# A change to a kernel

A Trainium2 kernel in raw Bass. Each change is traced through the code before it is run; then its result is given, and at the end why.

## The inputs

The reference program's inputs, by name, type and shape:

~~~text
x: float32 [32, 128, 512]
ctx_512: float32 [32, 128, 128]
g_xattn: float32 [1]
g_ffn: float32 [1]
L0_ffn_Wg1: float32 [8, 512]
L0_ffn_Wg2: float32 [8, 8]
L0_ffn_Wup: float32 [8, 256, 512]
L0_ffn_bup: float32 [8, 256]
L0_ffn_Wdown: float32 [8, 512, 256]
L0_ffn_bdown: float32 [8, 512]
~~~

## The kernel

This version passes the check below. Parts that the changes do not touch are left out, as marked.

~~~python
import concourse.bass as bass
from concourse import mybir
from contextlib import ExitStack
F32 = mybir.dt.float32
F32R = mybir.dt.float32r
BF16 = mybir.dt.bfloat16
I32 = mybir.dt.int32
U32 = mybir.dt.uint32
ALU = mybir.AluOpType
ACT = mybir.ActivationFunctionType
X_AXIS = mybir.AxisListType.X
P = 128
B, S, D = 32, 128, 512
KV, G, HD = 8, 4, 16
H = KV * G
E, HE = 8, 256
DC, HC = D // P, HE // P
PARTS = 6
QROWS = PARTS * HD
# ... lines 20 to 23 left out
REGION = P + B * S
TILES = 2 * B * S // P + E - 1
ROWS = E * REGION
WCHUNK = 512
WCOLS = E * (DC * HE + HC * D)
DOWN0 = E * DC * HE
EPS = 1e-5
# ... lines 31 to 38 stand in the diff
    return not isinstance(b, int) or 0 <= b < n
def turned(k, b):
# ... lines 41 to 43 left out
def wait(eng, sem, value):
    if not isinstance(value, int) or value > 0:
        eng.wait_ge(sem, value)
def pipeline(eng, step, steps, first, last, unroll):
    for s in range(first):
        step(s, s % unroll)
    with eng.Fori(0, (last - first) // unroll) as i:
        for u in range(unroll):
            step(i * unroll + (first + u), (first + u) % unroll)
    for s in range(last, steps):
        step(s, s % unroll)
def tile_pipeline(eng, step):
    first, unroll = 8, 16
    last = first + (TILES - first) // unroll * unroll
    for s in range(first):
        step(s, s % unroll, s == 0)
    with eng.Fori(0, (last - first) // unroll) as i:
        for u in range(unroll):
            step(i * unroll + (first + u), u, u == 0)
# ... lines 63 to 83 stand in the diff
        gates = sb("gates", [P, 2], F32)
        gates_raw = sb("gates_raw", [P, 2], F32)
        p12 = ExitStack()
# ... lines 87 to 93 stand in the diff
        c_in = [sb(f"c_in{i}", [P, P], F32, p1) for i in range(2)]
        q_nat = [sb(f"q_nat{i}", [P, H * 4 * HD], BF16, p1) for i in range(2)]
# ... lines 96 to 101 left out
        x_res = [sb(f"x_res{i}", [P, D], F32, p1) for i in range(2)]
        z_t = sb("z_t", [P, D], F32, p1)
# ... lines 104 to 107 left out
        before = sb("before", [P, P], BF16, p1)
# ... lines 109 to 116 left out
        mv_o = sb("mv_o", [P, 2], F32, p1)
        ve_o = sb("ve_o", [P, 1], F32, p1)
        rs_o = sb("rs_o", [P, 1], F32, p1)
        minus_half = sb("minus_half", [P, 1], F32, p1)
        eps = sb("eps", [P, 1], F32, p1)
        rden = sb("rden", [P, G * 4], F32, p1)
        th_sb = sb("th_sb", [E, S], F32, p1)
# ... lines 124 to 130 stand in the diff
        pos = sb("pos", [P, E], F32, p1)
# ... lines 132 to 145 stand in the diff
        t_sb = [sb(f"t_sb{i}", [P, HE], F32, p2) for i in range(2)]
# ... lines 147 to 153 stand in the diff
        row0 = sb("row0", [P, E], F32, p2)
        past = sb("past", [P, TILES * E], F32, p2)
        pastw = sb("pastw", [P, TILES * E], F32, p2)
        tile_e = sb("tile_e", [P, TILES], F32, p2)
        tile_r = sb("tile_r", [P, TILES], F32, p2)
        tab_e = sb("tab_e", [P, TILES], I32, p2)
        tab_r = sb("tab_r", [P, TILES], I32, p2)
        upto = sb("upto", [P, E * E], F32, p2)
        upton = sb("upton", [P, E * E], F32, p2)
# ... lines 163 to 180 stand in the diff
        const_dma = sem("const_dma")
        gate_ready = sem("gate_ready")
# ... lines 183 to 197 left out
        rden_done, att_done, res_done = (sem(n) for n in ("rden_done", "att_done", "res_done"))
        res_stored = [sem(f"res_stored{i}") for i in range(2)]
# ... lines 200 to 226 stand in the diff
        def ring2(b, p, per=16):
# ... lines 228 to 239 stand in the diff
                b, p = s - O_LOAD, (u - O_LOAD) % 2
                if valid(b):
                    wait(sp, q_lo, b - 1)
                    sp.dma_start(x_in[p][:, :], x_d[bass.ds(b, 1), :, :].rearrange("a s d -> (a s) d")).then_inc(x_loaded[p], 16)
# ... lines 244 to 250 left out
                if valid(b):
                    max_rows(b, p, 1)
                    wait(sp, z_done, b - 1)
                    wait(sp, res_stored[p], ring2(b - 2, p))
                    sp.dma_start(x_res[p][:, :], x_d[bass.ds(b, 1), :, :].rearrange("a s d -> (a s) d")).then_inc(res_loaded[p], 16)
                b, p = s - O_S, (u - O_S) % 2
                if valid(b):
# ... lines 258 to 269 stand in the diff
                sp.dma_start(dst[QROWS:QROWS + MROWS, MHALF * half:MHALF * (half + 1), :],
                             mt_sb[half][:, :]).then_inc(mrow[half], 16)
            pipeline(sp, step, STEPS, LOOP0, B, RING)
            for p in range(2):
                sp.wait_ge(res_stored[p], ring2(B - 2 + p, p))
            sp.drain().then_inc(phase1_over, 1)
            sp.wait_ge(phase1_over, 4)
            sp.wait_ge(scatter_over, 1)
# ... lines 278 to 319 stand in the diff
            def hold(i, n):
                wait(pool, held[i], n)
                g.tensor_tensor(tock[:, i:i + 1], tick[:, :], tick[:, :], ALU.mult).then_inc(held[i], 1)
            g.memset(ident_f[:, :], 0.0).then_inc(const_ready, 1)
            g.memset(ident_b[:, :], 0.0).then_inc(const_ready, 1)
            g.memset(before[:, :], 0.0).then_inc(const_ready, 1)
            g.memset(ones_b[:, :], 1.0).then_inc(const_ready, 1)
# ... lines 327 to 333 stand in the diff
                g.memset(nm_parts[i][:, :], 1.0).then_inc(const_ready, 1)
            g.iota(ebase[:, :], [[REGION, E]], base=P, channel_multiplier=0,
                   allow_small_or_imprecise_dtypes=True).then_inc(const_ready, 1)
            g.iota(run[:, :], [[REGION, E]], base=P, channel_multiplier=0,
                   allow_small_or_imprecise_dtypes=True).then_inc(const_ready, 1)
            g.iota(iota_t[:, :], [[1, TILES]], base=0, channel_multiplier=0,
# ... lines 340 to 346 stand in the diff
            g.affine_select(out=before[:, :], in_=before[:, :], compare_op=ALU.is_ge, fill=1.0, base=0,
                            pattern=[[-1, P]], channel_multiplier=1).then_inc(const_ready, 1)
            last = g.memset(v_aug[0][:, :].rearrange("p (k c) -> p k c", c=32)[:, :, HD:HD + 1], 1.0)
            for i in range(1, RING):
                last = g.memset(v_aug[i][:, :].rearrange("p (k c) -> p k c", c=32)[:, :, HD:HD + 1], 1.0)
            last.then_inc(const_ready, 1)
            def step(s, u):
                b0 = s - O_LOAD
                b1, p1_ = s - O_NORM, (u - O_NORM) % 2
                b5, p5_, q5 = s - O_OUT, (u - O_OUT) % 2, (u - O_OUT) % RING
                b8, q8 = s - O_SLOT, (u - O_SLOT) % RING
# ... lines 358 to 380 left out
                if valid(b1):
                    pool.wait_ge(k_mid, b1 + 1)
                    g.tensor_tensor(kn[:, :, 0, :], rem, kn[:, :, 1, :], ALU.subtract).then_inc(k_lo, 1)
                    pool.wait_ge(q_hi, b1 + 1)
                    g.tensor_tensor(xv, xv, qn[:, :, 1, :], ALU.subtract).then_inc(q_rem, 1)
# ... lines 386 to 392 stand in the diff
                if valid(b0):
                    pool.wait_ge(n_mv, b0 + 1)
                    wait(pool, n_done, b0)
                    g.tensor_tensor(ve_n[:, :], mv_n[:, 1:2], eps[:, :], ALU.add).then_inc(n_ve, 1)
                    pool.wait_ge(n_ve, b0 + 1)
                    g.tensor_tensor(rs_n[:, :], ve_n[:, :], minus_half[:, :], ALU.pow).then_inc(n_rs, 1)
                if valid(b5):
                    pool.wait_ge(o_mv, b5 + 1)
                    g.tensor_tensor(ve_o[:, :], mv_o[:, 1:2], eps[:, :], ALU.add).then_inc(o_ve, 1)
                    pool.wait_ge(o_ve, b5 + 1)
                    g.tensor_tensor(rs_o[:, :], ve_o[:, :], minus_half[:, :], ALU.pow).then_inc(o_rs, 1)
            pipeline(pool, step, STEPS, LOOP0, B, RING)
# ... lines 405 to 428 stand in the diff
            act.dma_start(gates_raw[:, 0:1], gx_d.rearrange("(a n) -> a n", a=1).to_broadcast([P, 1])).then_inc(const_dma, 16)
            act.dma_start(gates_raw[:, 1:2], gf_d.rearrange("(a n) -> a n", a=1).to_broadcast([P, 1])).then_inc(const_dma, 16)
# ... lines 431 to 437 stand in the diff
                b1, p1_, r1 = s - O_NORM, (u - O_NORM) % 2, (u - O_NORM) % RING
                b2, p2_ = s - O_QT, (u - O_QT) % 2
                b4 = s - O_ST
                b5 = s - O_OUT
                b6 = s - O_GATE
                for k in range(KV):
                    if valid(b4):
# ... lines 445 to 450 left out
                        a.activation(probs[:, k * G * S:(k + 1) * G * S], st_ps[k % 2][:, :], ACT.Exp,
                                     scale=HD ** -0.5).then_inc(exp_done, 1)
# ... lines 453 to 456 left out
                    if k not in TURN_DVE and valid(b2):
                        act.wait_ge(qt_done, b2 * KV + k + 1)
                        wait(act, st_done, (b2 - 2) * KV + k + 1)
                        a.activation(kq[p2_][0:QROWS, k * KQ:(k + 1) * KQ],
                                     qt_ps[k % 2][:, :].bitcast(BF16)[0:QROWS, 0:KQ], ACT.Copy).then_inc(qt_act, 1)
                    if k == 1 and valid(b5):
                        act.wait_ge(pv_done, 2 * b5 + 2)
# ... lines 464 to 471 stand in the diff
                    if k == 0 and valid(b1):
                        act.wait_ge(c_loaded[p1_], ring2(b1, p1_))
                        wait(act, qt_done, (b1 - 1) * KV)
                        kn = k_nat[p1_][:, :].rearrange("p (k j d) -> p k j d", j=PARTS, d=HD)
# ... lines 476 to 491 left out
                    if k == 6 and valid(b1):
                        wait(act, pv_done, 2 * (b1 - 3))
                        a.activation(v_aug[r1][:, :].rearrange("p (k c) -> p k c", c=32)[:, :, 0:HD],
                                     c_in[p1_][:, :].rearrange("p (k d) -> p k d", d=HD), ACT.Copy,
                                     scale=gates[:, 0:1]).then_inc(v_done, 1)
                    if k == 7 and valid(s):
# ... lines 498 to 529 stand in the diff
                          .rearrange("p (k c) -> p k c", c=G + 1)[:, :, 1:] for j in range(MROWS))
                cnt = 2 * b + half + 1
                if n == 0:
                    wait(dve, mt_done, cnt - 2)
# ... lines 534 to 542 left out
            def weights_sum(b, grp):
                o = bank_b[:, :].rearrange("p (g k c) -> p g k c", g=G, c=32)
                dve.wait_ge(on_done, 2 * b + grp + 1)
                v.reciprocal(rden[:, :].rearrange("p (g k) -> p g k", g=G), o[:, :, :, HD]).then_inc(rden_done, 1)
            def attend(b, q, grp):
# ... lines 548 to 556 stand in the diff
            def step(s, u):
                b0, p0_ = s - O_LOAD, (u - O_LOAD) % 2
                b1, p1_ = s - O_NORM, (u - O_NORM) % 2
                b2, p2_ = s - O_QT, (u - O_QT) % 2
                b3, p3_ = s - O_S, (u - O_S) % 2
# ... lines 562 to 568 stand in the diff
                        n = b3 * KV + k
                        dve.wait_ge(s_done, n + 1)
                        v.tensor_reduce(nmax[p3_][:, k * G:(k + 1) * G],
                                        s_ps[k % 2][:, :].rearrange("p (g t) -> p g t", g=G),
# ... lines 573 to 578 left out
                    if k == 0:
                        if valid(b7):
                            dve.wait_ge(lg_copied, b7 + 1)
                        if valid(b4):
# ... lines 583 to 589 stand in the diff
                        if valid(b8):
                            dve.wait_ge(pos_done, b8 + 1)
                            v.tensor_tensor_reduce(out=junk[:, 0:E], in0=m1[p8_][:, :], in1=pos[:, :], scale=1.0,
                                                   scalar=0.0, op0=ALU.mult, op1=ALU.add,
                                                   accum_out=slot_f[:, 0:1]).then_inc(slot_done, 1)
                            v.tensor_tensor_reduce(out=junk[:, E:2 * E], in0=m2[p8_][:, :], in1=pos[:, :], scale=1.0,
                                                   scalar=0.0, op0=ALU.mult, op1=ALU.add,
                                                   accum_out=slot_f[:, 1:2]).then_inc(slot_done, 1)
                    if k == 1:
                        if valid(b5):
                            weights_sum(b5, 0)
# ... lines 601 to 613 stand in the diff
                            dve.wait_ge(n_rs, b1 + 1)
                            v.tensor_scalar(x_in[p1_][:, :], x_in[p1_][:, :], mv_n[:, 0:1], rs_n[:, :], ALU.subtract,
# ... lines 616 to 631 stand in the diff
                    if k == 4:
# ... lines 633 to 679 left out
            def then(ins):
                step_of(ins)
                dve.wait_ge(tab_step, link[0])
# ... lines 683 to 696 left out
            pv_ = past[:, :].rearrange("p (t e) -> p t e", e=E)
            pw_ = pastw[:, :].rearrange("p (t e) -> p t e", e=E)
# ... lines 699 to 702 left out
            step_of(v.tensor_scalar(live[:, :], tile_e[:, :], float(E), None, ALU.is_lt))
            then(v.tensor_reduce(tile_r[:, :], pw_, X_AXIS, ALU.add))
            then(v.scalar_tensor_tensor(row_f[:, :], iota_t[:, :], float(P), tile_r[:, :], ALU.mult, ALU.add))
# ... lines 706 to 735 stand in the diff
                    wait(dve, up_done, t - 1)
                    v.tensor_tensor(zl[p][:, :], bank[p][:, :], zh[p][:, :].bitcast(F32),
                                    ALU.subtract).then_inc(zl_done, 1)
                t, p = s - 2, (u - 2) % 2
                if valid(t, TILES):
                    e = expert[0]
                    if isinstance(t, int) and t == 0:
                        dve.wait_ge(bup_loaded, 16)
                    dve.wait_ge(up_done, t + 1)
                    wait(dve, tanh_done, t - 1)
                    v.tensor_tensor(u_sb[p][:, :], bank[2 + p][:, 0:HE], bup[:, bass.ds(e * HE, HE)],
                                    ALU.add).then_inc(u_done, 1)
                    dve.wait_ge(tanh_done, t + 1)
# ... lines 749 to 780 stand in the diff
                b3, p3_ = s - O_S, (u - O_S) % 2
                b4, p4_, r4 = s - O_ST, (u - O_ST) % 2, (u - O_ST) % RING
                b5, r5 = s - O_OUT, (u - O_OUT) % RING
                b6, q6 = s - O_GATE, (u - O_GATE) % RING
                b7, p7_ = s - O_ROUTE, (u - O_ROUTE) % 2
                b8 = s - O_SLOT
                def weighted_sum(b, r, grp):
                    for j in range(4):
                        k = 4 * grp + j
                        last = t_.matmul(bank_a[32 * j:32 * j + 32, :], v_aug[r][:, 32 * k:32 * k + 32],
# ... lines 791 to 793 left out
                def rows_back(b, grp):
                    pe.wait_ge(o_copied, 2 * b + grp + 1)
                    for g_ in range(G):
                        last = t_.transpose(bank_b[:, P * g_:P * g_ + P], o_sb[:, S * g_:S * g_ + S], ident_f[:, :])
# ... lines 798 to 802 left out
                for k in range(KV):
                    if valid(b2):
# ... lines 805 to 811 left out
                        for g_ in range(G):
# ... lines 813 to 815 left out
                            last = t_.transpose(dst[4 * HD:QROWS, cols], q_nat[p2_][:, c0 + HD:c0 + 3 * HD],
                                                ident_b[:, :], tile_position=(0, 4 * HD))
                        last.then_inc(qt_done, 1)
                    if valid(b3):
# ... lines 820 to 823 left out
                        for g_ in range(G):
                            last = t_.matmul(s_ps[k % 2][:, P * g_:P * g_ + P],
# ... lines 826 to 870 left out
                    if k == 4 and valid(b6):
# ... lines 872 to 876 left out
                        for c in range(DC):
                            last = t_.matmul(bank_a[0:E, 0:S], wg1[:, c * E:(c + 1) * E], z_t[:, P * c:P * c + P],
# ... lines 879 to 918 left out
            pe.wait_ge(phase1_over, 4)
            pe.wait_ge(tab_done, 2)
            expert = [None, None]
            def tile_step(s, u, fresh):
# ... lines 923 to 931 stand in the diff
                t, p = s - 3, (u - 3) % 2
                if valid(t, TILES):
                    pe.wait_ge(h_done, t + 1)
                    for c in range(HC):
                        last = t_.transpose(bank[4 + p][:, P * c:P * c + P], h_sb[p][:, P * c:P * c + P], ident_f[:, :])
                    last.then_inc(ht_done, 1)
                t, p = s - 2, (u - 2) % 2
                if valid(t, TILES):
                    pe.wait_ge(zl_done, t + 1)
                    o = bank[2 + p][:, 0:HE]
                    for c in range(DC):
                        cols = bass.ds(expert[0] * (DC * HE) + c * HE, HE)
                        t_.matmul(o, zh[p][:, P * c:P * c + P], w_hi[:, cols], start=(c == 0), stop=False)
                        t_.matmul(o, zh[p][:, P * c:P * c + P], w_lo[:, cols], start=False, stop=False)
                        last = t_.matmul(o, zl[p][:, P * c:P * c + P], w_hi[:, cols], start=False, stop=(c == DC - 1))
                    last.then_inc(up_done, 1)
                t, p = s - 3, (u - 3) % 2
                if valid(t, TILES):
                    if fresh:
                        expert[1] = expert_of(pe, t)
                    wait(pe, y_done, t - 1)
                    pe.wait_ge(hl_done, t + 1)
                    for c in range(HC):
                        cols = bass.ds(expert[1] * (HC * D) + (DOWN0 + c * D), D)
                        o = bank[6 + p][:, :]
                        t_.matmul(o, hh[p][:, P * c:P * c + P], w_hi[:, cols], start=(c == 0), stop=False)
                        t_.matmul(o, hh[p][:, P * c:P * c + P], w_lo[:, cols], start=False, stop=False)
# ... lines 959 to 965 stand in the diff
    import concourse.bacc as bacc
    from concourse.bass_utils import run_bass_kernel_spmd
    wup, wdown = np.asarray(L0_ffn_Wup), np.asarray(L0_ffn_Wdown)
    up = wup.reshape(E, HE, DC, P).transpose(3, 0, 2, 1).reshape(P, DOWN0)
# ... lines 970 to 981 left out
    for name in _INS:
# ... lines 983 to 989 stand in the diff
~~~

## The check

Each version is built for the chip and then run in the instruction-level simulator with its race detector on. The run must end, and the outputs must be finite and agree with the reference within bounds. A version can fail by a data race, a semaphore race, a deadlock, NaN or inf, wrong values, a read of memory that it has not written, or a refusal by the build. The simulator fills memory that was never written with NaN and refuses most reads of bytes that still belong to an earlier tile.

## Change 1, to the kernel above

~~~diff
--- before.py
+++ after.py
@@ -31,8 +31,9 @@
 O_LOAD, O_NORM, O_QT, O_S, O_ST, O_OUT, O_GATE, O_ROUTE, O_SLOT = range(9)
 STEPS = B + O_SLOT
 LOOP0 = 12
-MIXLAG = 4
-MIXRING = 8
+ZROW = D + 4
+TOK, GAP, IDX = D, D + 1, D + 2
+ZRING = 8
 TURN_DVE = (0, 2, 4)
 RING = 4
 def valid(b, n=B):
@@ -63,21 +64,18 @@
     for s in range(last, TILES + 4):
         step(s, s % unroll, s == last)
 def block_kernel(nc, x_d, ctx_d, gx_d, gf_d, wg1_d, wg2_d, w_d, bup_d, bdn_d, out_d):
-    slots_d = nc.dram_tensor("slots", (ROWS, D), F32, kind="Internal").ap()
-    y_d = nc.dram_tensor("expert_out", (TILES * P, D), F32, kind="Internal").ap()
-    x2_d = nc.dram_tensor("x2_scratch", (B, S, D), F32, kind="Internal").ap()
+    slots_d = nc.dram_tensor("slots", (ROWS, ZROW), F32, kind="Internal").ap()
     top = ExitStack()
     with top:
         def sb(name, shape, dt, stack=top):
             return stack.enter_context(nc.sbuf_tensor(name, shape, dt))
         def sem(name):
             return top.enter_context(nc.semaphore(name))
-        slot_all = sb("slot_all", [P, 2 * B], F32)
-        gap_all = sb("gap_all", [P, B], F32)
+        tok_all = sb("tok_all", [P, B], I32)
         run = sb("run", [P, E], F32)
         ebase = sb("ebase", [P, E], F32)
         tick = sb("tick", [P, 1], F32)
-        tock = sb("tock", [P, 3], F32)
+        tock = sb("tock", [P, 2], F32)
         ident_f = sb("ident_f", [P, P], F32)
         iota_t = sb("iota_t", [P, TILES], F32)
         e_diff = sb("e_diff", [P, E * E], F32)
@@ -87,7 +85,7 @@
         w_hi = sb("w_hi", [P, WCOLS], F32R, p12)
         w_lo = sb("w_lo", [P, WCOLS], F32R, p12)
         p1 = ExitStack()
-        z = [sb(f"z{i}", [P, D], F32, p1) for i in range(RING)]
+        z = [sb(f"z{i}", [P, ZROW], F32, p1) for i in range(RING)]
         slot_i = [sb(f"slot_i{i}", [P, 2], I32, p1) for i in range(RING)]
         wst = sb("wst", [P, WCHUNK], F32, p1)
         x_in = [sb(f"x_in{i}", [P, D], F32, p1) for i in range(2)]
@@ -124,7 +122,6 @@
         lg_sb = [sb(f"lg_sb{i}", [P, E], F32, p1) for i in range(2)]
         top8 = sb("top8", [P, E], F32, p1)
         idx8 = sb("idx8", [P, E], U32, p1)
-        idxf = sb("idxf", [P, 2], F32, p1)
         m1 = [sb(f"m1_{i}", [P, E], F32, p1) for i in range(2)]
         m2 = [sb(f"m2_{i}", [P, E], F32, p1) for i in range(2)]
         m12 = [sb(f"m12_{i}", [P, E], BF16, p1) for i in range(2)]
@@ -132,14 +129,10 @@
         junk = sb("junk", [P, 3 * E], F32, p1)
         slot_f = sb("slot_f", [P, 2], F32, p1)
         p1.close()
-        p23 = ExitStack()
-        r_in = [sb(f"r_in{i}", [P, D], F32, p23) for i in range(MIXRING)]
-        coef = [sb(f"coef{i}", [P, B], F32, p23) for i in range(2)]
-        rows_all = sb("rows_all", [P, 2 * B], I32, p23)
         p2 = ExitStack()
         bup = sb("bup", [P, E * HE], F32, p2)
         bdn = sb("bdn", [P, E * D], F32, p2)
-        z_s = [sb(f"z_s{i}", [P, D], F32, p2) for i in range(RING)]
+        z_s = [sb(f"z_s{i}", [P, ZROW], F32, p2) for i in range(ZRING)]
         zh = [sb(f"zh{i}", [P, D], F32R, p2) for i in range(2)]
         zl = [sb(f"zl{i}", [P, D], F32R, p2) for i in range(2)]
         u_sb = [sb(f"u_sb{i}", [P, HE], F32, p2) for i in range(2)]
@@ -147,7 +140,13 @@
         h_sb = [sb(f"h_sb{i}", [P, HE], F32, p2) for i in range(2)]
         hh = [sb(f"hh{i}", [P, HE], F32R, p2) for i in range(2)]
         hl = [sb(f"hl{i}", [P, HE], F32R, p2) for i in range(2)]
-        y_sb = [sb(f"y_sb{i}", [P, D], F32, p2) for i in range(2)]
+        y_sb = [sb(f"y_sb{i}", [P, D], F32, p2) for i in range(RING)]
+        bias_y = [sb(f"bias_y{i}", [P, D], F32, p2) for i in range(2)]
+        egap = [sb(f"egap{i}", [P, 1], F32, p2) for i in range(RING)]
+        den = [sb(f"den{i}", [P, 1], F32, p2) for i in range(RING)]
+        rden_e = [sb(f"rden_e{i}", [P, 1], F32, p2) for i in range(RING)]
+        num = [sb(f"num{i}", [P, 1], F32, p2) for i in range(RING)]
+        coef = [sb(f"coef{i}", [P, 1], F32, p2) for i in range(RING)]
         count = sb("count", [P, E], F32, p2)
         ntile = sb("ntile", [P, E], F32, p2)
         tend = sb("tend", [P, E], F32, p2)
@@ -163,18 +162,8 @@
         live = sb("live", [P, TILES], F32, p2)
         row_f = sb("row_f", [P, TILES], F32, p2)
         drop = sb("drop", [P, E + 1], F32, p2)
-        shift = sb("shift", [P, 2 * B], F32, p2)
-        egap = sb("egap", [P, B], F32, p2)
-        sden = sb("sden", [P, B], F32, p2)
         p2.close()
-        p23.close()
         p12.close()
-        p3 = ExitStack()
-        r_late = sb("r_late", [P, (B - MIXRING) * D], F32, p3)
-        g_idx = [sb(f"g_idx{i}", [P, 2], I32, p3) for i in range(MIXRING)]
-        y1 = [sb(f"y1_{i}", [P, D], F32, p3) for i in range(MIXRING)]
-        y2 = [sb(f"y2_{i}", [P, D], F32, p3) for i in range(MIXRING)]
-        p3.close()
         bank = [top.enter_context(nc.psum_tensor(f"bank{i}", [P, 512], F32)) for i in range(8)]
         s_ps, st_ps, qt_ps, bank_a, bank_b = bank[0:2], bank[2:4], bank[4:6], bank[6], bank[7]
         const_ready = sem("const_ready")
@@ -200,27 +189,22 @@
         o_stats, o_mv, o_ve, o_rs, z_done = (sem(n) for n in ("o_stats", "o_mv", "o_ve", "o_rs", "z_done"))
         zt_done, zt_copied, lg1_done, th_done, lg2_done, lg_copied = (
             sem(n) for n in ("zt_done", "zt_copied", "lg1_done", "th_done", "lg2_done", "lg_copied"))
-        top_done, idx_done, idxf_done, masks_done, m12_done, gap_done = (
-            sem(n) for n in ("top_done", "idx_done", "idxf_done", "masks_done", "m12_done", "gap_done"))
-        rank_done, pos_done, run_done, slot_done, sloti_done, slotall_done = (
-            sem(n) for n in ("rank_done", "pos_done", "run_done", "slot_done", "sloti_done", "slotall_done"))
+        top_done, idx_done, idxf_done, masks_done, m12_done, tok_done = (
+            sem(n) for n in ("top_done", "idx_done", "idxf_done", "masks_done", "m12_done", "tok_done"))
+        rank_done, pos_done, run_done, slot_done, sloti_done = (
+            sem(n) for n in ("rank_done", "pos_done", "run_done", "slot_done", "sloti_done"))
         scattered = [sem(f"scattered{i}") for i in range(RING)]
-        phase1_over, phase2_over = sem("phase1_over"), sem("phase2_over")
+        phase1_over = sem("phase1_over")
         bup_loaded, bdn_loaded, scatter_over = sem("bup_loaded"), sem("bdn_loaded"), sem("scatter_over")
-        tab_step, tab_done, pads_done, exp2_done, coef_step = (
-            sem(n) for n in ("tab_step", "tab_done", "pads_done", "exp2_done", "coef_step"))
-        tile_loaded = [sem(f"tile_loaded{i}") for i in range(RING)]
+        tab_step, tab_done, pads_done = (sem(n) for n in ("tab_step", "tab_done", "pads_done"))
+        tile_loaded = [sem(f"tile_loaded{i}") for i in range(ZRING)]
+        egap_done, den_done, num_done, coef_done, bias_done = (
+            sem(n) for n in ("egap_done", "den_done", "num_done", "coef_done", "bias_done"))
         ft_done, zh_done, zl_done, up_done, u_done, tanh_done, h_done = (
             sem(n) for n in ("ft_done", "zh_done", "zl_done", "up_done", "u_done", "tanh_done", "h_done"))
         ht_done, hh_done, hl_done, dn_done, y_done = (sem(n) for n in ("ht_done", "hh_done", "hl_done", "dn_done", "y_done"))
-        y_stored = [sem(f"y_stored{i}") for i in range(2)]
-        held = [sem(f"held{i}") for i in range(3)]
-        gi_done = sem("gi_done")
-        y1_loaded = [sem(f"y1_loaded{i}") for i in range(MIXRING)]
-        y2_loaded = [sem(f"y2_loaded{i}") for i in range(MIXRING)]
-        r_loaded = [sem(f"r_loaded{i}") for i in range(MIXRING)]
-        mix1, mix2 = sem("mix1"), sem("mix2")
-        stored = [sem(f"stored{i}") for i in range(MIXRING)]
+        landed = [sem(f"landed{i}") for i in range(RING)]
+        held = [sem(f"held{i}") for i in range(2)]
         def expert_of(eng, t):
             return eng.value_load(tab_e[0:1, bass.ds(t, 1)], min_val=0, max_val=E - 1)
         block = top.enter_context(nc.Block())
@@ -228,12 +212,8 @@
             return (b - p) * (per // 2) + per
         def ring4(b, q, per):
             return (b - q) * (per // 4) + per
-        def mixed(b, q):
-            return (b - q) * (16 // MIXRING) + 16
-        def residual(b):
-            if isinstance(b, int) and b < MIXRING:
-                return r_in[b][:, :]
-            return r_late[:, bass.ds(b * D - MIXRING * D, D)]
+        def added(t, q):
+            return (t - q) * (16 // RING) + 16
         @block.sync
         def _(sp):
             def step(s, u):
@@ -258,12 +238,12 @@
                     max_rows(b, p, 0)
                 b, p = s - O_OUT, (u - O_OUT) % 2
                 if isinstance(s, int) and s == 2:
-                    sp.wait_ge(const_ready, 22)
+                    sp.wait_ge(const_ready, 24)
                     sp.dma_start(slots_d.rearrange("(e r) d -> r e d", e=E)[0:P, :, :],
-                                 z_t[:, :].unsqueeze(1).to_broadcast([P, E, D])).then_inc(pads_done, 16)
+                                 z[0][:, :].unsqueeze(1).to_broadcast([P, E, ZROW])).then_inc(pads_done, 16)
                 if valid(b):
                     sp.wait_ge(res_done, b + 1)
-                    sp.dma_start(x2_d[bass.ds(b, 1), :, :].rearrange("a s d -> (a s) d"), x_res[p][:, :]).then_inc(res_stored[p], 16)
+                    sp.dma_start(out_d[bass.ds(b * S, S), :], x_res[p][:, :]).then_inc(res_stored[p], 16)
             def max_rows(b, p, half):
                 sp.wait_ge(mt_copied, 2 * b + half + 1)
                 dst = kq[p][:, :].rearrange("r (m s) -> r m s", s=S)
@@ -278,42 +258,19 @@
             sp.wait_ge(pads_done, 16)
             sp.wait_ge(tab_done, 1)
             def tile_step(s, u, fresh):
-                t, r = s, u % RING
+                t, r = s, u % ZRING
                 if valid(t, TILES):
                     row = sp.value_load(tab_r[0:1, bass.ds(t, 1)], min_val=0, max_val=ROWS - P)
-                    wait(sp, ft_done, t - RING + 1)
+                    if not isinstance(t, int) or t >= ZRING:
+                        sp.wait_ge(landed[r % RING], added(t - ZRING, r % RING))
                     sp.dma_start(z_s[r][:, :], slots_d[bass.ds(row, P), :]).then_inc(tile_loaded[r], 16)
                     if isinstance(t, int) and t == 1:
                         sp.dma_start(bup[:, :], bup_d.to_broadcast([P, E * HE])).then_inc(bup_loaded, 16)
                     if isinstance(t, int) and t == 3:
                         sp.dma_start(bdn[:, :], bdn_d.to_broadcast([P, E * D])).then_inc(bdn_loaded, 16)
-                q = s - (TILES + 4 - MIXRING)
-                if isinstance(s, int) and q >= 0:
-                    load_residual(q, q)
-                t, p = s - 4, u % 2
-                if valid(t, TILES):
-                    sp.wait_ge(y_done, t + 1)
-                    sp.dma_start(y_d[bass.ds(t * P, P), :], y_sb[p][:, :]).then_inc(y_stored[p], 16)
-            def load_residual(b, q):
-                sp.dma_start(residual(b), x2_d[bass.ds(b, 1), :, :].rearrange("a s d -> (a s) d")).then_inc(r_loaded[q], 16)
             tile_pipeline(sp, tile_step)
-            for p in range(2):
-                last = TILES - 1 - (TILES - 1 - p) % 2
-                sp.wait_ge(y_stored[p], ring2(last, p))
-            sp.drain().then_inc(phase2_over, 1)
-            sp.wait_ge(phase2_over, 5)
-            def mix_step(s, q):
-                b = s + MIXRING
-                if valid(b):
-                    sp.wait_ge(r_loaded[q], mixed(s, q))
-                    load_residual(b, q)
-                b, q = s - MIXLAG, (q - MIXLAG) % MIXRING
-                if valid(b):
-                    sp.wait_ge(mix2, b + 1)
-                    sp.dma_start(out_d[bass.ds(b, 1), :, :].rearrange("a s d -> (a s) d"), residual(b)).then_inc(stored[q], 16)
-            pipeline(sp, mix_step, B + MIXLAG, 2 * MIXRING, B - MIXRING, MIXRING)
-            for q in range(MIXRING):
-                sp.wait_ge(stored[q], mixed(B - MIXRING + q, q))
+            for q in range(RING):
+                sp.wait_ge(landed[q], added(TILES - 1 - (TILES - 1 - q) % RING, q))
         @block.gpsimd
         def _(pool):
             g = nc.gpsimd
@@ -327,7 +284,7 @@
             g.memset(minus_half[:, :], -0.5).then_inc(const_ready, 1)
             g.memset(eps[:, :], EPS).then_inc(const_ready, 1)
             g.memset(tick[:, :], 1.0).then_inc(const_ready, 1)
-            g.memset(z_t[:, :], 0.0).then_inc(const_ready, 1)
+            g.memset(z[0][:, :], 0.0).then_inc(const_ready, 1)
             for i in range(RING):
                 g.memset(v_aug[i][:, :], 0.0).then_inc(const_ready, 1)
             for i in range(2):
@@ -340,7 +297,9 @@
                    allow_small_or_imprecise_dtypes=True).then_inc(const_ready, 1)
             g.iota(e_diff[:, :], [[-1, E], [1, E]], base=0, channel_multiplier=0,
                    allow_small_or_imprecise_dtypes=True).then_inc(const_ready, 1)
-            pool.wait_ge(const_ready, 18)
+            g.iota(tok_all[:, :], [[S, B]], base=0, channel_multiplier=1).then_inc(const_ready, 1)
+            pool.wait_ge(const_ready, 19)
+            g.iota(z[0][:, TOK:TOK + 1].bitcast(I32), [[0, 1]], base=B * S, channel_multiplier=1).then_inc(const_ready, 1)
             for m in (ident_f, ident_b):
                 g.affine_select(out=m[:, :], in_=m[:, :], compare_op=ALU.not_equal, fill=1.0, base=0,
                                 pattern=[[-1, P]], channel_multiplier=1).then_inc(const_ready, 1)
@@ -386,7 +345,7 @@
                 if valid(b5):
                     pool.wait_ge(res_loaded[p5_], ring2(b5, p5_))
                     pool.wait_ge(att_done, 2 * b5 + 2)
-                    g.tensor_tensor(x_res[p5_][:, :], x_res[p5_][:, :], z[q5][:, :], ALU.add).then_inc(res_done, 1)
+                    g.tensor_tensor(x_res[p5_][:, :], x_res[p5_][:, :], z[q5][:, 0:D], ALU.add).then_inc(res_done, 1)
                 if valid(b1):
                     pool.wait_ge(q_mid, b1 + 1)
                     g.tensor_tensor(qn[:, :, 3, :], xv, qn[:, :, 2, :], ALU.subtract).then_inc(q_lo, 1)
@@ -405,24 +364,17 @@
             for q in range(RING):
                 pool.wait_ge(scattered[q], ring4(B - RING + q, q, 32))
             pool.drain().then_inc(scatter_over, 1)
-            pool.drain().then_inc(phase2_over, 1)
-            pool.wait_ge(phase2_over, 5)
-            def mix_step(s, q):
-                b = s
-                if isinstance(b, int) and b < MIXRING:
-                    idx = rows_all[:, 2 * b:2 * b + 2]
-                else:
-                    pool.wait_ge(mix2, b - MIXRING + 1)
-                    hold(1, b - MIXRING)
-                    g.tensor_copy(g_idx[q][:, :], rows_all[:, bass.ds(b * 2, 2)]).then_inc(gi_done, 1)
-                    pool.wait_ge(gi_done, b - MIXRING + 1)
-                    hold(2, b - MIXRING)
-                    idx = g_idx[q][:, :]
-                for j, (y, done) in enumerate(((y1[q], y1_loaded[q]), (y2[q], y2_loaded[q]))):
-                    g.indirect_dma_start(out=y[:, :], out_offset=None, in_=y_d,
-                                         in_offset=bass.IndirectOffsetOnAxis(ap=idx[:, j:j + 1], axis=0)
-                                         ).then_inc(done, 16)
-            pipeline(pool, mix_step, B, 2 * MIXRING, B, MIXRING)
+            def tile_step(s, u, fresh):
+                t, q, r = s - 4, (u - 4) % RING, (u - 4) % ZRING
+                if valid(t, TILES):
+                    pool.wait_ge(y_done, t + 1)
+                    if not isinstance(t, int) or t > 0:
+                        pool.wait_ge(landed[(q - 1) % RING], added(t - 1, (q - 1) % RING))
+                    hold(1, t)
+                    g.indirect_dma_start(
+                        out=out_d, out_offset=bass.IndirectOffsetOnAxis(ap=z_s[r][:, TOK:TOK + 1].bitcast(I32), axis=0),
+                        in_=y_sb[q][:, :], in_offset=None, compute_op=ALU.add).then_inc(landed[q], 16)
+            tile_pipeline(pool, tile_step)
         @block.scalar
         def _(act):
             a = nc.scalar
@@ -431,7 +383,7 @@
             act.dma_start(wg1[:, :], wg1_d).then_inc(const_dma, 16)
             act.dma_start(wg2[:, :], wg2_d).then_inc(const_dma, 16)
             act.wait_ge(const_dma, 64)
-            act.wait_ge(const_ready, 22)
+            act.wait_ge(const_ready, 24)
             a.activation(gates[:, :], gates_raw[:, :], ACT.Tanh).then_inc(gate_ready, 1)
             act.wait_ge(gate_ready, 1)
             def step(s, u):
@@ -464,8 +416,6 @@
                         act.wait_ge(on_done, 2 * b5 + 1)
                         a.activation(o_sb[:, :], bank_a[:, :], ACT.Copy).then_inc(o_copied, 1)
                     if k == 2 and valid(b6):
-                        if isinstance(b6, int) and b6 == 0:
-                            act.wait_ge(pads_done, 16)
                         act.wait_ge(zt_done, b6 + 1)
                         wait(act, lg1_done, b6)
                         a.activation(z_t[:, :], bank_b[:, :], ACT.Copy).then_inc(zt_copied, 1)
@@ -498,32 +448,46 @@
                         act.wait_ge(w_loaded, 16 * (s + 1))
                         a.activation(w_hi[:, bass.ds(s * WCHUNK, WCHUNK)], wst[:, :], ACT.Copy).then_inc(w_hi_done, 1)
             pipeline(act, step, STEPS, LOOP0, B, RING)
-            act.wait_ge(gap_done, B)
             act.drain().then_inc(phase1_over, 1)
             act.wait_ge(phase1_over, 4)
-            a.activation(egap[:, :], gap_all[:, :], ACT.Exp).then_inc(exp2_done, 1)
+            act.wait_ge(tab_done, 2)
             def tile_step(s, u, fresh):
+                if valid(s - 3, TILES):
+                    expert = expert_of(act, s - 3)
                 t, p = s - 3, (u - 3) % 2
                 if valid(t, TILES):
                     act.wait_ge(ht_done, t + 1)
                     wait(act, dn_done, t - 1)
-                    a.activation(hh[p][:, :], bank[4 + p][:, 0:HE], ACT.Copy).then_inc(hh_done, 1)
-                t, p = s - 1, (u - 1) % 2
+                    a.activation(hh[p][:, :], bank[4 + p][:, 0:HE], ACT.Copy, scale=0.5).then_inc(hh_done, 1)
+                t, p, q, r = s - 1, (u - 1) % 2, (u - 1) % RING, (u - 1) % ZRING
                 if valid(t, TILES):
                     act.wait_ge(ft_done, t + 1)
                     wait(act, up_done, t - 1)
                     a.activation(zh[p][:, :], bank[p][:, :], ACT.Copy).then_inc(zh_done, 1)
+                    wait(act, coef_done, t - RING + 1)
+                    a.activation(egap[q][:, :], z_s[r][:, GAP:GAP + 1], ACT.Exp).then_inc(egap_done, 1)
+                t, p, q = s - 3, (u - 3) % 2, (u - 3) % RING
+                if valid(t, TILES):
+                    if isinstance(t, int) and t == 0:
+                        act.wait_ge(bdn_loaded, 16)
+                    act.wait_ge(coef_done, t + 1)
+                    wait(act, y_done, t - 1)
+                    a.activation(bias_y[p][:, :], bdn[:, bass.ds(expert * D, D)], ACT.Copy,
+                                 scale=coef[q][:, :]).then_inc(bias_done, 1)
+                t, q = s - 1, (u - 1) % RING
+                if valid(t, TILES):
+                    act.wait_ge(egap_done, t + 1)
+                    a.activation(den[q][:, :], egap[q][:, :], ACT.Copy, bias=1.0).then_inc(den_done, 1)
                 t, p = s - 2, (u - 2) % 2
                 if valid(t, TILES):
                     act.wait_ge(u_done, t + 1)
                     wait(act, h_done, t - 1)
                     a.activation(t_sb[p][:, :], u_sb[p][:, :], ACT.Tanh, scale=0.5).then_inc(tanh_done, 1)
             tile_pipeline(act, tile_step)
-            act.drain().then_inc(phase2_over, 1)
         @block.vector
         def _(dve):
             v = nc.vector
-            dve.wait_ge(const_ready, 22)
+            dve.wait_ge(const_ready, 24)
             def max_part(b, p, half, n):
                 src = nmax[p][:, H // 2 * half:H // 2 * (half + 1)].rearrange("p (k g) -> p k g", g=G)
                 hi, lo = (nm_parts[half][:, MHALF * j:MHALF * (j + 1)]
@@ -548,9 +512,11 @@
                 o = bank_b[:, :].rearrange("p (g k c) -> p g k c", g=G, c=32)
                 dve.wait_ge(rden_done, 2 * b + grp + 1)
                 if grp == 0:
+                    if isinstance(b, int) and b == 0:
+                        dve.wait_ge(pads_done, 16)
                     wait(dve, scattered[q], ring4(b - RING, q, 32))
                 v.tensor_tensor(
-                    z[q][:, :].rearrange("p (k g d) -> p g k d", g=G, d=HD)[:, :, 4 * grp:4 * grp + 4, :],
+                    z[q][:, 0:D].rearrange("p (k g d) -> p g k d", g=G, d=HD)[:, :, 4 * grp:4 * grp + 4, :],
                     o[:, :, :, 0:HD],
                     rden[:, :].rearrange("p (g k) -> p g k", g=G).unsqueeze(3).to_broadcast([P, G, 4, HD]),
                     ALU.mult).then_inc(att_done, 1)
@@ -562,7 +528,7 @@
                 b4 = s - O_ST
                 b5, p5_, q5 = s - O_OUT, (u - O_OUT) % 2, (u - O_OUT) % RING
                 b6, p6_, q6 = s - O_GATE, (u - O_GATE) % 2, (u - O_GATE) % RING
-                b7, p7_ = s - O_ROUTE, (u - O_ROUTE) % 2
+                b7, p7_, q7 = s - O_ROUTE, (u - O_ROUTE) % 2, (u - O_ROUTE) % RING
                 b8, p8_, q8 = s - O_SLOT, (u - O_SLOT) % 2, (u - O_SLOT) % RING
                 for k in range(KV):
                     if valid(b3):
@@ -583,7 +549,7 @@
                             max_copy(b4, 1, bank_a)
                         if valid(b6):
                             dve.wait_ge(o_rs, b6 + 1)
-                            v.tensor_scalar(z[q6][:, :], x_res[p6_][:, :], mv_o[:, 0:1], rs_o[:, :], ALU.subtract,
+                            v.tensor_scalar(z[q6][:, 0:D], x_res[p6_][:, :], mv_o[:, 0:1], rs_o[:, :], ALU.subtract,
                                             ALU.mult).then_inc(z_done, 1)
                         if valid(b7):
                             v.max(top8[:, :], lg_sb[p7_][:, :]).then_inc(top_done, 1)
@@ -601,13 +567,13 @@
                         if valid(b8):
                             dve.wait_ge(slot_done, 2 * b8 + 2)
                             v.tensor_copy(slot_i[q8][:, :], slot_f[:, :]).then_inc(sloti_done, 1)
-                            v.tensor_copy(slot_all[:, bass.ds(b8 * 2, 2)], slot_f[:, :]).then_inc(slotall_done, 1)
                         if valid(b5):
                             attend(b5, q5, 0)
                         if valid(b7):
                             dve.wait_ge(top_done, b7 + 1)
-                            v.tensor_tensor(gap_all[:, bass.ds(b7, 1)], top8[:, 1:2], top8[:, 0:1],
-                                            ALU.subtract).then_inc(gap_done, 1)
+                            v.tensor_tensor(z[q7][:, GAP:GAP + 1], top8[:, 1:2], top8[:, 0:1],
+                                            ALU.subtract).then_inc(tok_done, 1)
+                            v.tensor_copy(z[q7][:, TOK:TOK + 1].bitcast(I32), tok_all[:, bass.ds(b7, 1)]).then_inc(tok_done, 1)
                             v.max_index(idx8[:, :], top8[:, :], lg_sb[p7_][:, :]).then_inc(idx_done, 1)
                     if k == 2:
                         if valid(b1):
@@ -616,16 +582,16 @@
                                             ALU.mult).then_inc(n_done, 1)
                         if valid(b7):
                             dve.wait_ge(idx_done, b7 + 1)
-                            v.tensor_copy(idxf[:, :], idx8[:, 0:2]).then_inc(idxf_done, 1)
+                            v.tensor_copy(z[q7][:, IDX:IDX + 2], idx8[:, 0:2]).then_inc(idxf_done, 1)
                     if k == 3:
                         if valid(b7):
                             dve.wait_ge(idxf_done, b7 + 1)
-                            v.tensor_scalar(m1[p7_][:, :], e_diff[:, 0:E], idxf[:, 0:1], None,
+                            v.tensor_scalar(m1[p7_][:, :], e_diff[:, 0:E], z[q7][:, IDX:IDX + 1], None,
                                             ALU.is_equal).then_inc(masks_done, 1)
                         if valid(b3):
                             max_part(b3, p3_, 0, 0)
                         if valid(b7):
-                            v.tensor_scalar(m2[p7_][:, :], e_diff[:, 0:E], idxf[:, 1:2], None,
+                            v.tensor_scalar(m2[p7_][:, :], e_diff[:, 0:E], z[q7][:, IDX + 1:IDX + 2], None,
                                             ALU.is_equal).then_inc(masks_done, 1)
                         if valid(b3):
                             max_part(b3, p3_, 0, 1)
@@ -706,30 +672,17 @@
             v.scalar_tensor_tensor(tab_r[:, :], row_f[:, :], row0[:, 0:1], live[:, :], ALU.add,
                                    ALU.mult).then_inc(tab_done, 1)
             v.tensor_scalar(tab_e[:, :], tile_e[:, :], float(E - 1), None, ALU.min).then_inc(tab_done, 1)
-            bv = pastw[:, 0:2 * B * E].rearrange("p (n e) -> p n e", e=E)
-            then(v.tensor_tensor(bv, slot_all[:, :].unsqueeze(2).to_broadcast([P, 2 * B, E]),
-                                 ebase[:, :].unsqueeze(1).to_broadcast([P, 2 * B, E]), ALU.is_ge))
-            then(v.tensor_tensor(bv, bv, drop[:, 0:E].unsqueeze(1).to_broadcast([P, 2 * B, E]), ALU.mult))
-            then(v.tensor_reduce(shift[:, :], bv, X_AXIS, ALU.add))
-            then(v.tensor_tensor(rows_all[:, :], slot_all[:, :], shift[:, :], ALU.subtract))
-            dve.wait_ge(exp2_done, 1)
-            then(v.tensor_scalar(sden[:, :], egap[:, :], 1.0, None, ALU.add))
-            then(v.reciprocal(sden[:, :], sden[:, :]))
-            dve.wait_ge(gate_ready, 1)
-            then(v.tensor_scalar(coef[0][:, :], sden[:, :], gates[:, 1:2], None, ALU.mult))
-            v.tensor_tensor(coef[1][:, :], coef[0][:, :], egap[:, :], ALU.mult).then_inc(coef_step, 1)
             dve.wait_ge(tab_done, 2)
-            expert = [None, None]
+            expert = [None]
             def tile_step(s, u, fresh):
-                expert[1] = expert[0]
                 if valid(s - 2, TILES):
                     expert[0] = expert_of(dve, s - 2)
                 t, p = s - 3, (u - 3) % 2
                 if valid(t, TILES):
                     dve.wait_ge(hh_done, t + 1)
                     wait(dve, dn_done, t - 1)
-                    v.tensor_tensor(hl[p][:, :], bank[4 + p][:, 0:HE], hh[p][:, :].bitcast(F32),
-                                    ALU.subtract).then_inc(hl_done, 1)
+                    v.scalar_tensor_tensor(hl[p][:, :], bank[4 + p][:, 0:HE], 0.5, hh[p][:, :].bitcast(F32),
+                                           ALU.mult, ALU.subtract).then_inc(hl_done, 1)
                 t, p = s - 1, (u - 1) % 2
                 if valid(t, TILES):
                     dve.wait_ge(zh_done, t + 1)
@@ -749,32 +702,29 @@
                     wait(dve, ht_done, t - 1)
                     v.scalar_tensor_tensor(h_sb[p][:, :], t_sb[p][:, :], 1.0, u_sb[p][:, :], ALU.add,
                                            ALU.mult).then_inc(h_done, 1)
-                t, p = s - 3, (u - 3) % 2
-                if valid(t, TILES):
-                    e = expert_of(dve, t) if fresh else expert[1]
-                    if isinstance(t, int) and t == 0:
-                        dve.wait_ge(bdn_loaded, 16)
+                t, q, r = s - 2, (u - 2) % RING, (u - 2) % ZRING
+                if valid(t, TILES):
+                    dve.wait_ge(den_done, t + 1)
+                    v.tensor_scalar(num[q][:, :], z_s[r][:, IDX:IDX + 1], tile_e[:, bass.ds(t, 1)], egap[q][:, :],
+                                    ALU.is_equal, ALU.max).then_inc(num_done, 1)
+                    wait(dve, bias_done, t - RING + 1)
+                    v.reciprocal(rden_e[q][:, :], den[q][:, :]).then_inc(num_done, 1)
+                    dve.wait_ge(num_done, 2 * t + 2)
+                    v.tensor_scalar(coef[q][:, :], num[q][:, :], rden_e[q][:, :], gates[:, 1:2], ALU.mult,
+                                    ALU.mult).then_inc(coef_done, 1)
+                t, p, q = s - 3, (u - 3) % 2, (u - 3) % RING
+                if valid(t, TILES):
+                    dve.wait_ge(bias_done, t + 1)
                     dve.wait_ge(dn_done, t + 1)
-                    wait(dve, y_stored[p], ring2(t - 2, p))
-                    v.scalar_tensor_tensor(y_sb[p][:, :], bank[6 + p][:, :], 0.5, bdn[:, bass.ds(e * D, D)],
+                    if not isinstance(t, int) or t >= RING:
+                        dve.wait_ge(landed[q], added(t - RING, q))
+                    v.scalar_tensor_tensor(y_sb[q][:, :], bank[6 + p][:, :], coef[q][:, :], bias_y[p][:, :],
                                            ALU.mult, ALU.add).then_inc(y_done, 1)
             tile_pipeline(dve, tile_step)
-            dve.drain().then_inc(phase2_over, 1)
-            def mix_step(s, q):
-                b = s
-                dve.wait_ge(r_loaded[q], mixed(b, q))
-                dve.wait_ge(y1_loaded[q], mixed(b, q))
-                v.scalar_tensor_tensor(residual(b), y1[q][:, :], coef[0][:, bass.ds(b, 1)], residual(b),
-                                       ALU.mult, ALU.add).then_inc(mix1, 1)
-                dve.wait_ge(mix1, b + 1)
-                dve.wait_ge(y2_loaded[q], mixed(b, q))
-                v.scalar_tensor_tensor(residual(b), y2[q][:, :], coef[1][:, bass.ds(b, 1)], residual(b),
-                                       ALU.mult, ALU.add).then_inc(mix2, 1)
-            pipeline(dve, mix_step, B, MIXRING, B, MIXRING)
         @block.tensor
         def _(pe):
             t_ = nc.tensor
-            pe.wait_ge(const_ready, 22)
+            pe.wait_ge(const_ready, 24)
             pe.wait_ge(const_dma, 64)
             def step(s, u):
                 b2, p2_ = s - O_QT, (u - O_QT) % 2
@@ -923,9 +873,9 @@
                 expert[1] = expert[0]
                 if valid(s - 2, TILES):
                     expert[0] = expert_of(pe, s - 2)
-                t, p, r = s - 1, (u - 1) % 2, (u - 1) % RING
-                if valid(t, TILES):
-                    pe.wait_ge(tile_loaded[r], ring4(t, r, 16))
+                t, p, r = s - 1, (u - 1) % 2, (u - 1) % ZRING
+                if valid(t, TILES):
+                    pe.wait_ge(tile_loaded[r], (t - r) * (16 // ZRING) + 16)
                     for c in range(DC):
                         last = t_.transpose(bank[p][:, P * c:P * c + P], z_s[r][:, P * c:P * c + P], ident_f[:, :])
                     last.then_inc(ft_done, 1)
@@ -959,7 +909,6 @@
                         last = t_.matmul(o, hl[p][:, P * c:P * c + P], w_hi[:, cols], start=False, stop=(c == HC - 1))
                     last.then_inc(dn_done, 1)
             tile_pipeline(pe, tile_step)
-            pe.drain().then_inc(phase2_over, 1)
 _INS = ["x", "ctx_512", "g_xattn", "g_ffn", "wg1", "wg2", "w", "bup", "bdn"]
 def kernel(x, ctx_512, g_xattn, g_ffn, L0_ffn_Wg1, L0_ffn_Wg2, L0_ffn_Wup, L0_ffn_bup, L0_ffn_Wdown, L0_ffn_bdown):
     import numpy as np
@@ -983,7 +932,7 @@
         a = np.ascontiguousarray(data[name])
         arrays[f"in_{name}"] = a
         args.append(nc.dram_tensor(f"in_{name}", a.shape, mybir.dt.from_np(a.dtype), kind="ExternalInput").ap())
-    out = nc.dram_tensor("out", (B, S, D), F32, kind="ExternalOutput").ap()
+    out = nc.dram_tensor("out", (B * S + P, D), F32, kind="ExternalOutput").ap()
     block_kernel(nc, *args, out)
     r = run_bass_kernel_spmd(nc, [arrays], core_ids=[0])
-    return r.results[0]["out"]
+    return r.results[0]["out"][0:B * S].reshape(B, S, D)
~~~

### Trace

1. Hunks in order.
 - Constants: ZROW = 516, TOK/GAP/IDX = 512/513/514, ZRING = 8. MIXLAG and MIXRING go.
 - slots_d widens; y_d and x2_d go. tok_all replaces slot_all and gap_all; tock becomes [P, 2].
 - z widens; idxf goes; the p23 and p3 pools go.
 - z_s gets 8 slots, y_sb 4. New: bias_y, egap, den, rden_e, num, coef.
 - Semaphores: tok_done, landed[4], egap/den/num/coef/bias_done; held shrinks to 2; the phase2_over family goes.
 - Sync: pads come from z[0], residual goes to out_d, the tile load waits on landed; the mix phase goes.
 - Pool: two iotas, const_ready 19 then 24, accumulating indirect DMA into out_d.
 - ACT: hh scaled by 0.5, egap, bias_y, den.
 - DVE: pads_done wait in attend, TOK/GAP/IDX writes, coefficients, new y.
 - PE: tile_loaded ring of 8.
 - Output: B*S + P rows, sliced on return.

2. const_ready. The old wait was 18, then four increments (two identities, before, last) gave 22. One iota on tok_all makes 19. After that wait come the iota on z[0] TOK and the same four: 19 + 5 = 24. All four waits say 24. The TOK iota follows the z[0] memset through the wait for 19, so the overlap is ordered.

3. Pads. Sync at s == 2 waits for 24 and copies z[0] (zeros, TOK = B*S + partition) into the first 128 rows of each region. Who can overwrite z[0] first? attend for b = 0 at s = 5, and it now has `dve.wait_ge(pads_done, 16)`. The LayerNorm, GAP, TOK and IDX writes for b = 0 come later on DVE. ACT's removed pads_done wait guarded z_t, which is no longer the pad source. Closed.

4. Extra z columns. `tok_done` receives two increments per block and no printed line waits on it. Can the scatter read z before TOK and GAP are written? Both are issued at k == 1 of b7, before max_index. The idx_done, idxf_done, masks, pos_done and slot_done chain leads to sloti_done a step later, on DVE. The scatter's own wait is in left-out lines. The Trainium skill's VectorE page says the next op starts only when the pipe empties, and its TensorE page calls the DVE queue strict FIFO; several waited-on DVE ops come after the TOK write. Slot reuse: attend waits for `scattered[q]` of b - 4 before anything is written to z[q]. Closed on the printed lines.

5. Masks. m1 and m2 read z[q7] IDX and IDX + 1 after `idxf_done`, from the copy that wrote them as F32. TOK stays int32 bits: an I32 to I32 copy, then byte-copying DMAs. PE transposes use columns below 512. Good.

6. z_s ring. Load t waits `landed[r % 4]` at added(t - 8, r % 4). t = 8: r = 0, value 16. t = 12: r = 4, q = 0, (4 - 0)*4 + 16 = 32, the second landing on landed[0]. t = 70: r = 6, q = 2, added(62, 2) = 256, the sixteenth landing (2, 6, ..., 62). PE waits (t - r)*2 + 16: t = 8 gives 32. The readers of tile t - 8 (PE, ACT egap, DVE num, Pool offsets) all precede its landing. Closed.

7. Pool accumulate. t = 1: q = 1, waits landed[0] >= 16. t = 4: q = 0, waits landed[3] >= 16. So each accumulate follows the previous one's full landing, as the DMA page requires for accumulates on the same bytes. That chain also means no two DMAs on one landed[q] are in flight together, so partial counts cannot satisfy a wait. held[1] gets one increment per t, and tock column 1 exists.

8. Repeated indices in one DMA would lose additions. Within one expert a token appears once; pad rows carry B*S + row with row 0..127, distinct in a contiguous tile. Dead tiles have tab_r = 0 through live, so they read 128 distinct pad rows. The largest index is B*S + 127, inside out_d. Closed.

9. Residual base. Sync stores x_res to out_d and waits res_stored before its phase1_over increment. PE waits phase1_over 4, then dn_done, y_done and the accumulate follow. Ordered.

10. The tail rows B*S..B*S + 127 of out_d: who writes them before an accumulate reads them? The store covers `bass.ds(b * S, S)` only, and left-out lines predate those rows. So pad rows are added onto external output memory the kernel never set. If that memory starts as NaN, the tail becomes NaN; nothing reads it back except later adds to the same rows, and `[0:B * S]` drops it. Real tokens never touch it. Whether the simulator refuses or checks such an add for an external output is not settled by the printed lines, and the Trainium skill does not say. It stays a possible failure, E or G.

11. Coefficients, tile t. ACT step t + 1: egap after ft_done and coef_done >= t - 3; den after egap_done. DVE step t + 2: num after den_done, rden_e, `num_done` 2t + 2, coef. ACT step t + 3: bias_y after coef_done t + 1. DVE step t + 3: y after bias_done and dn_done. Trip t = 0: every reuse wait is non-positive and skipped. t = 5: egap[1] waits coef_done 2, so tile 1 is consumed; rden_e waits bias_done 2, so coef[1] has been read by ACT, while its y read is earlier on DVE and covered by the `num_done` wait before coef. bias_y[p] waits y_done t - 1. Fine.

12. Cycle? In step s ACT reaches bias (s - 3), whose coef is from DVE step s - 1, before tanh (s - 2), whose u_done comes early in DVE step s. DVE y at the end of step s needs bias, already ahead of tanh. y waits landed for t - 4, from Pool's earlier trip. Sync waits eight tiles back. No cycle.

13. Values. GAP <= 0, so egap <= 1; num = max(IDX == tile_e, egap) is 1 for the first choice, else egap. coef = num * gate/(1 + egap). The old 0.5 moves into hh and hl, so bank*coef + bdn*coef is coef*(bank + bdn). Equivalent. Operands: one PSUM input per DVE op, F32 pointer scalars, Copy with a pointer scale as v_aug has. gates is ordered to DVE through den_done.

14. Space and aliasing. Removing r_in (16 KiB) offsets z_s and y_sb growth, and r_late goes. bup, bdn and z_s overlie z and are loaded by sync after scatter_over.

15. Weighing: every ring, count and phase edge closes. The riskiest new access is the accumulate into the unset tail of out_d; the slice `r.results[0]["out"][0:B * S]` keeps it from the compared result. The forecast is a pass, with the tail as the main doubt.

Verdict before the run: it passes the check (chance of passing: 72 in 100).

### Result

The version passed the check. It also gave the right result on a Trainium2 chip.

## Why change 1 passed

A near version failed with a data race:

~~~text
RaceCondition: Single-core race (core 0)
READ(out) without proper synchronization with prior op WRITE(out) that updates landed3 to 288, but this READ only waited on landed3 >= 272. Both are SDMA packets (numbered per (queue, engine) ring, over the whole run, in the order their producers registered them): prior is packet #135 on SWDGE queue 0 (qPoolDynamic) engine 0; current is packet #136 on SWDGE queue 0 (qPoolDynamic) engine 0: same ring (engine 0), but no packet from #135 up to (not including) #136 carries DMB, and a bit on the later packet itself orders nothing before it. Remedy: DMB on the earlier packet (or one between them) if [cut]
[cut]
~~~

From that version to this one (the hunks that bear on the fault; 3 others are left out):

~~~diff
--- before.py
+++ after.py
@@ -217,5 +214,5 @@
             return (b - q) * (per // 4) + per
         def added(t, q):
-            return (t - q) * (16 // RING) + 32
+            return (t - q) * (16 // RING) + 16
         @block.sync
         def _(sp):
@@ -368,15 +365,10 @@
                 pool.wait_ge(scattered[q], ring4(B - RING + q, q, 32))
             pool.drain().then_inc(scatter_over, 1)
-            for q in range(RING):
-                pool.dma_start(warm[0:E, q * E:(q + 1) * E], wg2_d[:, :]).then_inc(landed[q], 16)
-            pool.wait_ge(start_done, 1)
             def tile_step(s, u, fresh):
                 t, q, r = s - 4, (u - 4) % RING, (u - 4) % ZRING
                 if valid(t, TILES):
-                    begun_at = pool.value_load(tab_s[0:1, bass.ds(t, 1)], min_val=0, max_val=TILES)
-                    for d in range(1, RING):
-                        k = (q - d) % RING
-                        pool.wait_ge(landed[k], ((begun_at + (RING - 1 - k)) >> 2) * 16 + 16)
                     pool.wait_ge(y_done, t + 1)
+                    if not isinstance(t, int) or t > 0:
+                        pool.wait_ge(landed[(q - 1) % RING], added(t - 1, (q - 1) % RING))
                     hold(1, t)
                     g.indirect_dma_start(
@@ -681,6 +673,4 @@
                                    ALU.mult).then_inc(tab_done, 1)
             v.tensor_scalar(tab_e[:, :], tile_e[:, :], float(E - 1), None, ALU.min).then_inc(tab_done, 1)
-            then(v.tensor_tensor(pw_, pv_, tend[:, :].unsqueeze(1).to_broadcast([P, TILES, E]), ALU.mult))
-            v.tensor_reduce(tab_s[:, :], pw_, X_AXIS, ALU.max).then_inc(start_done, 1)
             dve.wait_ge(tab_done, 2)
             expert = [None]
~~~

The riskiest place is the accumulating `g.indirect_dma_start(... compute_op=ALU.add)` into `out_d`. Two tiles can name the same token row, because each token goes to two experts. The DMA page says an accumulate reads its destination and writes it later, that nothing holds the bytes in between, and that the earlier DMA's semaphore must be waited for.

This version waits `landed[(q - 1) % RING]` at `added(t - 1, (q - 1) % RING)` before each issue. For t = 4 that is `landed[3]` at 16; for t = 5, `landed[0]` at (4 - 0)*4 + 16 = 32. Every accumulate is therefore behind all earlier ones.

The near version waited only for counts computed from `tab_s`, `((begun_at + (RING - 1 - k)) >> 2) * 16 + 16`, which cover only the tiles before `begun_at`, so tiles from `begun_at` onward could be in flight together. Its message names exactly that: a READ of `out` had waited on landed3 >= 272 while the prior WRITE brings landed3 to 288, one landing of 16 short. The packets sat on the same ring, #135 and #136, and the message says no DMB orders them, which agrees with the DMA page that one queue does not order two DMAs. Why `tab_s` gave the smaller count for that pair is not shown by the message.

The trace in hindsight. Step 7 decided it: each accumulate waits for the previous one's full landing, which is exactly what the near version lacked. Step 6 recounts correctly: `added(62, 2)` is (62 - 2)*4 + 16 = 256.

One unsupported step. Step 14 says bup, bdn and z_s "are loaded by sync after scatter_over"; the bytes they overlie may be others than z, since the printed lines give no addresses (z stands first in p1 with 4 * 516 * 4 = 8256 bytes a partition, while z_s stands in p2 behind bup and bdn, 8192 + 16384 bytes), but the wait `sp.wait_ge(scatter_over, 1)` does stand before the loads, so only "overlie z" is a guess.

Step 4 rested on left-out lines for the scatter's wait. It also leaned on the pipe emptying between DVE ops, which the same VectorE page calls a start-to-start gap and not a data-visibility fence, so that reason does not by itself make the TOK and GAP writes visible to the scatter; the pass shows only that the check accepted the order. The pass settles the doubt of step 10 for this check: adding into unset rows B*S to B*S + 127 of `out_d` was not refused; the returned slice drops them.

To carry over. When plain stores followed by separate reads are replaced by accumulating DMAs into shared rows, check that each accumulate waits for the full landing count of every earlier one that may touch the same row; a shared queue is no substitute.
